# Rescheduling the skill-weight scale estimation: which of gate, up and down use the DVE maximum and which the PE Gram, with the step tables for masks, spreads, casts and pieces

A Trainium2 kernel in raw Bass, reviewed for correctness before it was run.

## The reference

~~~python
import numpy as np
import jax
import jax.numpy as jnp
def _softmax(x, axis=-1):
    return jax.nn.softmax(x, axis=axis)
def _gelu(x):
    return jax.nn.gelu(x, approximate=True)
def _silu(x):
    return jax.nn.silu(x)
def _sigmoid(x):
    return jax.nn.sigmoid(x)
def _layernorm(x, axis=-1, eps=1e-05):
    m = jnp.mean(x, axis=axis, keepdims=True)
    v = jnp.var(x, axis=axis, keepdims=True)
    return (x - m) / jnp.sqrt(v + eps)
def _scatter_add(tgt, idx, src, axis=0):
    return tgt.at[idx].add(src)
def _segment_sum(src, seg, n):
    return jax.ops.segment_sum(src, seg, n)
kernel_name = 'mk_cond_resid_d1_seqx_r8_198ce9'
def setup_inputs(seed: int=0):
    np.random.seed(seed)
    _w = jnp.asarray
    def _rec_inputs():
        import jax
        import jax.numpy as jnp
        _rk = jax.random.key(seed)
        x = 7.22e-05 + 1 * jax.random.normal(jax.random.fold_in(_rk, 1), (32, 128, 128), jnp.float32)
        _lenS = 128 - jax.random.randint(jax.random.fold_in(_rk, 7), (32,), 0, max(1, 128 // 4) + 1, jnp.int32)
        _lenS2 = 128 - jax.random.randint(jax.random.fold_in(_rk, 8), (32,), 0, max(1, 128 // 4) + 1, jnp.int32)
        cond_8 = -0.104238 + 1.01173 * jax.random.normal(jax.random.fold_in(_rk, 11), (32, 8), jnp.float32)
        return (x, cond_8)
    x, cond_8 = _rec_inputs()
    def _L0_cond_setup():
        import jax, jax.numpy as jnp
        import numpy as np
        TOP_K = 2
        NUM_MOE_LAYERS = 12
        def _gemma_mlp(x, gate_w, up_w, down_w):
            g = jnp.einsum('bsh,hi->bsi', x, gate_w)
            u = jnp.einsum('bsh,hi->bsi', x, up_w)
            return jnp.einsum('bsi,ih->bsh', jax.nn.gelu(g, approximate=True) * u, down_w)
        key = jax.random.key(seed)
        ks = jax.random.split(key, 8)
        B, S, H, I, E = (32, 32, 128, 512, 8)
        std = 0.02
        return {'x': jax.random.normal(ks[0], (B, S, H), jnp.float32), 'router_logits': jax.random.normal(ks[1], (B, E), jnp.float32), 'skill_gate': jax.random.normal(ks[2], (E, H, I), jnp.float32) * std, 'skill_up': jax.random.normal(ks[3], (E, H, I), jnp.float32) * std, 'skill_down': jax.random.normal(ks[4], (E, I, H), jnp.float32) * std, 'shared_gate': jax.random.normal(ks[5], (H, I), jnp.float32) * std, 'shared_up': jax.random.normal(ks[6], (H, I), jnp.float32) * std, 'shared_down': jax.random.normal(ks[7], (I, H), jnp.float32) * std}
    _L0_cond_all = _L0_cond_setup()
    _L0_cond_in = {k: v for k, v in _L0_cond_all.items() if k in ('skill_gate', 'skill_up', 'skill_down', 'shared_gate', 'shared_up', 'shared_down')}
    del _L0_cond_all
    return {'x': x, 'cond_8': cond_8, 'L0_cond_skill_gate': _L0_cond_in['skill_gate'], 'L0_cond_skill_up': _L0_cond_in['skill_up'], 'L0_cond_skill_down': _L0_cond_in['skill_down'], 'L0_cond_shared_gate': _L0_cond_in['shared_gate'], 'L0_cond_shared_up': _L0_cond_in['shared_up'], 'L0_cond_shared_down': _L0_cond_in['shared_down']}
def reference(x, cond_8, L0_cond_skill_gate, L0_cond_skill_up, L0_cond_skill_down, L0_cond_shared_gate, L0_cond_shared_up, L0_cond_shared_down):
    import jax
    import jax.numpy as jnp
    def _L0_cond_ref(x, router_logits, skill_gate, skill_up, skill_down, shared_gate, shared_up, shared_down):
        import jax, jax.numpy as jnp
        import numpy as np
        TOP_K = 2
        NUM_MOE_LAYERS = 12
        def _gemma_mlp(x, gate_w, up_w, down_w):
            g = jnp.einsum('bsh,hi->bsi', x, gate_w)
            u = jnp.einsum('bsh,hi->bsi', x, up_w)
            return jnp.einsum('bsi,ih->bsh', jax.nn.gelu(g, approximate=True) * u, down_w)
        B = x.shape[0]
        E = skill_gate.shape[0]
        rw = jax.nn.softmax(router_logits.astype(jnp.float32), axis=-1)
        w, sel = jax.lax.top_k(rw, TOP_K)
        w = w / w.sum(axis=-1, keepdims=True)
        w = w.astype(x.dtype)
        scale = 1.0 / NUM_MOE_LAYERS
        w = scale * w + (1.0 - scale) * jax.lax.stop_gradient(w)
        dense_w = jnp.zeros((B, E), x.dtype).at[jnp.arange(B)[:, None], sel].add(w)
        def step(acc, params):
            g, u, d, we = params
            return (acc + we[:, None, None] * _gemma_mlp(x, g, u, d), None)
        out, _ = jax.lax.scan(step, jnp.zeros_like(x), (skill_gate, skill_up, skill_down, dense_w.T))
        out = out + _gemma_mlp(x, shared_gate, shared_up, shared_down)
        return out
    x = x + _L0_cond_ref(x, cond_8, L0_cond_skill_gate, L0_cond_skill_up, L0_cond_skill_down, L0_cond_shared_gate, L0_cond_shared_up, L0_cond_shared_down)
    return x
_drawn_inputs = setup_inputs
def setup_inputs(seed=0):
    import zlib
    import numpy as np
    out = dict(_drawn_inputs(seed))
    spreads = {}
    factors = {'cond_8': 7.115,
     'L0_cond_skill_gate': 6.409,
     'L0_cond_skill_up': 6.323,
     'L0_cond_skill_down': 6.326,
     'L0_cond_shared_gate': 4.734,
     'L0_cond_shared_up': 4.652,
     'L0_cond_shared_down': 4.649}
    for name, (base, spread) in spreads.items():
        noise = np.random.default_rng([zlib.crc32(name.encode()), seed]).standard_normal(out[name].shape)
        drawn = base * np.exp(spread * noise) if base else spread * noise
        out[name] = jnp.asarray(drawn.astype(out[name].dtype))
    for name, factor in factors.items():
        out[name] = (out[name] * factor).astype(out[name].dtype)
    return out
~~~

## The kernel before

This version passed the check below.

~~~python
from contextlib import ExitStack
import concourse.bass as bass
from concourse import mybir
ALU = mybir.AluOpType
ACT = mybir.ActivationFunctionType
AX = mybir.AxisListType
F32 = mybir.dt.float32
F16 = mybir.dt.float16
BF16 = mybir.dt.bfloat16
I32 = mybir.dt.int32
U32 = mybir.dt.uint32
P = 128
TOP_K = 2
NUM_MOE_LAYERS = 12
EXP_MASK = 0x3F800000
SCALE_FIELD = 204
INV_FIELD = 254 - SCALE_FIELD
ONE_EXP = float(2 ** 23)
HIDDEN_SHIFT = float(2.0 ** -43)
NORM_FLOOR = float(2.0 ** -40)
ROW_FLOOR = NORM_FLOOR / P
def build(nc, xT, cond, skills, shared, outT):
    B, E = cond.shape
    H = xT.shape[0]
    S = xT.shape[1] // B
    W = shared.shape[1]
    I = W // 3
    C = I // P
    GR = 512 // S
    G = B // GR
    GN = GR * S
    assert H == P and S == P and I == GN and C == 4 and G == 8 and E == 8
    GATE, UP, DOWN = 0, 1, 2
    SH = G * C
    SK = B * TOP_K
    STEPS = SH + SK
    LAG = 6
    NH = LAG + 1
    N32 = 4
    XF, XA = 2, 5
    NG = 3
    ctx = ExitStack()
    with ctx:
        def sb(name, shape, dt):
            return ctx.enter_context(nc.sbuf_tensor(name, shape, dt))
        def ps(name, shape, dt=F32):
            return ctx.enter_context(nc.psum_tensor(name, shape, dt))
        def sem(name):
            return ctx.enter_context(nc.semaphore(name))
        xT32 = sb("xT32", [P, B * S], F32)
        x2 = sb("x2", [P, B, 2, S], F16)
        wsh32 = sb("wsh32", [P, W], F32)
        wsh = sb("wsh", [P, 3, 2, I], F16)
        wsk32 = sb("wsk32", [P, 3 * E * I], F32)
        wsk = sb("wsk", [P, 3 * 2 * E * I], F16)
        gel = sb("gel", [P, NG, GN], F32)
        h32 = sb("h32", [P, N32, GN], F32)
        h2 = sb("h2", [P, NH, C, 2, S], F16)
        zeros = sb("zeros", [P, GN], BF16)
        ones = sb("ones", [P, P], BF16)
        ident = sb("ident", [P, P], F32)
        parts = sb("parts", [P, E // 2], F32)
        floor = sb("floor", [P, 3 + XF], BF16)
        diag = sb("diag", [P, P], BF16)
        DC, GC, UC, XC, KC = 0, 1, 2, 3, 3 + G
        NS = 6 + G
        n_all = sb("n_all", [P, NS], F32)
        top = sb("top", [P, NS], F32)
        top2 = sb("top2", [P, NS], BF16)
        e_bits = sb("e_bits", [P, NS], U32)
        s_bits = sb("s_bits", [P, NS], I32)
        i_bits = sb("i_bits", [P, NS], I32)
        sc = s_bits[:, :].bitcast(F32)
        inv = i_bits[:, :].bitcast(F32)
        sh_gate = sb("sh_gate", [P, G], F32)
        sh_factor = sb("sh_factor", [P, G], F32)
        sh_inv = sb("sh_inv", [P, G], F32)
        sk_gate = sb("sk_gate", [P, G], F32)
        sk_factor = sb("sk_factor", [P, B, TOP_K], F32)
        sk_inv = sb("sk_inv", [P, G], F32)
        up_inv = sb("up_inv", [P, 1], F32)
        tmp_g = sb("tmp_g", [P, G], F32)
        tmp_k = sb("tmp_k", [P, 2, G], F32)
        logits = sb("logits", [B, E], F32)
        neg_max = sb("neg_max", [B, 1], F32)
        expv = sb("expv", [B, E], F32)
        expsum = sb("expsum", [B, 1], F32)
        rsum = sb("rsum", [B, 1], F32)
        probs = sb("probs", [B, E], F32)
        top_v = sb("top_v", [B, 8], F32)
        top_i = sb("top_i", [B, 8], U32)
        pair = sb("pair", [B, 1], F32)
        rpair = sb("rpair", [B, 1], F32)
        w_raw = sb("w_raw", [B, TOP_K], F32)
        w_live = sb("w_live", [B, TOP_K], F32)
        route = sb("route", [B, 2 * TOP_K], F32)
        warm = sb("warm", [B, 2], F32)
        ones32 = sb("ones32", [B, P], F32)
        spread = sb("spread", [B, B, 2 * TOP_K], F32)
        wexp = sb("wexp", [P, B, TOP_K], F32)
        PER_WORD = 2 * GR
        digit = sb("digit", [1, G, PER_WORD], F32)
        digits = sb("digits", [1, G, PER_WORD], F32)
        words_f = sb("words_f", [1, G], F32)
        words = sb("words", [1, G], I32)
        g_ps = [ps(f"g_ps{k}", [P, GN]) for k in range(2)]
        u_ps = [ps(f"u_ps{k}", [P, GN]) for k in range(2)]
        o_ps = [ps(f"o_ps{k}", [P, GN]) for k in range(2)]
        n_ps = [ps(f"n_ps{k}", [P, GN]) for k in range(2)]
        cond_in = sem("cond_in")
        x_in = [sem(f"x_in{n}") for n in range(4)]
        sh_in = [sem(f"sh_in{q}") for q in range(3)]
        sk_in = [sem(f"sk_in{q}") for q in range(3)]
        zeros_ok = sem("zeros_ok")
        zeroed = sem("zeroed")
        consts = sem("consts")
        r_negmax = sem("r_negmax")
        r_exp = sem("r_exp")
        r_step = sem("r_step")
        r_spread = sem("r_spread")
        r_routed = sem("r_routed")
        r_wexp = sem("r_wexp")
        r_words = sem("r_words")
        top_ok = sem("top_ok")
        part_ok = sem("part_ok")
        gram_ok = sem("gram_ok")
        diag_ok = sem("diag_ok")
        norm_ok = sem("norm_ok")
        n_red = sem("n_red")
        s_step = sem("s_step")
        scaled = sem("scaled")
        t_step = sem("t_step")
        tab_sh = sem("tab_sh")
        tab_sk = sem("tab_sk")
        x_hi_ok = sem("x_hi_ok")
        x_lo_ok = sem("x_lo_ok")
        sh_hi_ok = sem("sh_hi_ok")
        sh_lo_ok = sem("sh_lo_ok")
        sk_hi_ok = sem("sk_hi_ok")
        sk_lo_ok = sem("sk_lo_ok")
        g_ready = sem("g_ready")
        u_ready = sem("u_ready")
        gelu_ok = sem("gelu_ok")
        h_ok = sem("h_ok")
        hi_ok = sem("hi_ok")
        first_down = sem("first_down")
        lo_ok = sem("lo_ok")
        group_done = sem("group_done")
        row_done = sem("row_done")
        group_added = sem("group_added")
        row_added = sem("row_added")
        stored = sem("stored")
        FIRST, X_NEXT, K_GATE, X_REST, K_UP, K_DOWN = range(6)
        K_OF = (K_GATE, K_UP, K_DOWN)
        GRAMS = (K_GATE, K_UP)
        COLS = [(DC, XC + XF), (XC + XF, XC + XA), (KC, KC + 1), (XC + XA, XC + G), (KC + 1, KC + 2), (KC + 2, KC + 3)]
        def group(t):
            return t // C
        TOP_AT = {1: (2,), 3: (3, 4), 10: (5,), 11: (6,), 12: (7,)}
        TOP_OF = {FIRST: 3 + XF, X_NEXT: 3 + XA, X_REST: 3 + G, K_DOWN: 4 + G}
        PART_AT = {16: 0, 18: 1, 20: 2, 22: 3}
        K_STEPS = [5, 10]
        MASK_AT = {3: X_NEXT, 9: K_GATE, 12: X_REST, 14: K_UP, 23: K_DOWN}
        SPREAD_AT = {4: X_NEXT, 11: K_GATE, 14: X_REST, 16: K_UP, 26: K_DOWN}
        ROUTE_AT = 6
        ROUTED_AT = 11
        TABLE_AT = {4: X_NEXT, 15: X_REST}
        SKILL_TABLES_AT = 27
        X_AT = {3: 0, 5: 2, 8: 3, 11: 4, 15: 5, 19: 6, 23: 7}
        X_NTH = {1: 1} | {j: n + 2 for n, j in enumerate(X_AT.values())}
        EG = 2
        PIECES = {12 + 2 * n: n for n in range(3 * E // EG)}
        def lag(t):
            return 3 if t < 12 else 4 if t < 18 else 5 if t < 24 else LAG
        def down_of(t):
            return t - lag(t)
        def x_part(j, part):
            return x2[:, j * GR:(j + 1) * GR, part, :]
        def x_full(j):
            return xT32[:, j * GN:(j + 1) * GN].rearrange("p (r s) -> p r s", r=GR)
        def piece_of(n):
            kind, g = divmod(n, E // EG)
            w = EG * I
            a = (kind * E // EG + g) * w
            hi, lo = ((2 * kind + part) * E * I + g * w for part in range(2))
            return kind, wsk32[:, a:a + w], wsk[:, hi:hi + w], wsk[:, lo:lo + w]
        wsk_bytes = wsk[:, :].bitcast(mybir.dt.uint8)
        def high_bits(ap):
            return ap.bitcast(BF16).rearrange("p (n two) -> p n two", two=2)[:, :, 1]
        def hidden_hi(t):
            return h2[:, t % NH, :, 0, :]
        def hidden_lo(t):
            return h2[:, t % NH, :, 1, :]
        def hidden_full(t):
            return h32[:, t % N32, :].rearrange("p (c s) -> p c s", c=C)
        block = ctx.enter_context(nc.Block())
        @block.sync
        def _(sp):
            sp.dma_start(logits[:, :], cond).then_inc(cond_in, 16)
            for q in (GATE, UP, DOWN):
                sp.dma_start(wsh32[:, q * I:(q + 1) * I], shared[:, q * I:(q + 1) * I]).then_inc(sh_in[q], 16)
            for n, (a, b) in enumerate(((1, XF), (XF, XA), (XA, G))):
                sp.dma_start(xT32[:, a * GN:b * GN], xT[:, a * GN:b * GN]).then_inc(x_in[1 + n], 16)
            for q in (GATE, UP, DOWN):
                sp.dma_start(wsk32[:, q * E * I:(q + 1) * E * I], skills[:, q * E * I:(q + 1) * E * I]).then_inc(sk_in[q], 16)
            for j in range(G - 1):
                sp.wait_ge(row_added, GR * (j + 1))
                sp.dma_start(outT[:, j * GN:(j + 1) * GN], xT32[:, j * GN:(j + 1) * GN]).then_inc(stored, 16)
            for a, b in ((B - GR, B - 1), (B - 1, B)):
                sp.wait_ge(row_added, b)
                sp.dma_start(outT[:, a * S:b * S], xT32[:, a * S:b * S]).then_inc(stored, 16)
            sp.wait_ge(stored, 16 * (G + 1))
        @block.gpsimd
        def _(pool):
            nc.gpsimd.memset(zeros[:, :], 0.0).then_inc(zeros_ok, 1)
            nc.gpsimd.memset(ones32[:, :], 1.0).then_inc(consts, 1)
            nc.gpsimd.memset(ones[:, :], 1.0).then_inc(consts, 1)
            nc.gpsimd.memset(floor[:, :], ROW_FLOOR).then_inc(consts, 1)
            nc.gpsimd.memset(ident[:, :], 0.0).then_inc(zeroed, 1)
            pool.wait_ge(zeroed, 1)
            nc.gpsimd.affine_select(out=ident[:, :], in_=ident[:, :], compare_op=ALU.not_equal, fill=1.0, base=0,
                                    pattern=[[-1, P]], channel_multiplier=1).then_inc(consts, 1)
            for m in range(PER_WORD):
                last = nc.gpsimd.memset(digit[:, :, m], float(8 ** m))
            last.then_inc(consts, 1)
            def shared_tables(n):
                a, b = (0 if n == FIRST else COLS[n][0] - XC), COLS[n][1] - XC
                nth = (FIRST, X_NEXT, X_REST).index(n) + 1
                pool.wait_ge(scaled, n + 1)
                if n == FIRST:
                    nc.gpsimd.tensor_scalar(up_inv[:, :], inv[:, UC:UC + 1], 1.0 / HIDDEN_SHIFT, None, ALU.mult).then_inc(t_step, 1)
                nc.gpsimd.tensor_scalar(sh_factor[:, a:b], sc[:, XC + a:XC + b], HIDDEN_SHIFT, sc[:, GC:GC + 1], ALU.mult, ALU.mult)
                nc.gpsimd.tensor_scalar(sh_gate[:, a:b], inv[:, XC + a:XC + b], inv[:, GC:GC + 1], None, ALU.mult)
                pool.wait_ge(t_step, nth)
                nc.gpsimd.tensor_scalar(tmp_g[:, a:b], inv[:, XC + a:XC + b], up_inv[:, 0:1], inv[:, DC:DC + 1],
                                        ALU.mult, ALU.mult).then_inc(t_step, 1)
                pool.wait_ge(t_step, nth + 1)
                nc.gpsimd.tensor_tensor(sh_inv[:, a:b], tmp_g[:, a:b], sh_gate[:, a:b], ALU.mult).then_inc(tab_sh, 1)
            def skill_tables():
                ix, sx = inv[:, XC:XC + G], sc[:, XC:XC + G]
                pool.wait_ge(scaled, K_DOWN + 1)
                nc.gpsimd.tensor_scalar(tmp_k[:, 0, :], sx, HIDDEN_SHIFT, sc[:, KC:KC + 1], ALU.mult, ALU.mult)
                nc.gpsimd.tensor_scalar(tmp_k[:, 1, :], ix, inv[:, KC + 1:KC + 2], 1.0 / HIDDEN_SHIFT, ALU.mult, ALU.mult)
                nc.gpsimd.tensor_scalar(sk_gate[:, :], ix, inv[:, KC:KC + 1], inv[:, KC + 2:KC + 3], ALU.mult, ALU.mult).then_inc(t_step, 1)
                pool.wait_ge(t_step, 5)
                nc.gpsimd.tensor_tensor(sk_inv[:, :], tmp_k[:, 1, :], sk_gate[:, :], ALU.mult).then_inc(t_step, 1)
                pool.wait_ge(t_step, 6)
                nc.gpsimd.tensor_scalar(sk_gate[:, :], ix, inv[:, KC:KC + 1], None, ALU.mult)
                pool.wait_ge(r_wexp, 1)
                nc.gpsimd.tensor_tensor(sk_factor[:, :, :].rearrange("p (j r) k -> p j (r k)", r=GR),
                                        tmp_k[:, 0, :].unsqueeze(2).broadcast_to([P, G, GR * TOP_K]),
                                        wexp[:, :, :].rearrange("p (j r) k -> p j (r k)", r=GR), ALU.mult).then_inc(tab_sk, 1)
            shared_tables(FIRST)
            for t in range(C, STEPS):
                pool.wait_ge(hi_ok, t - C + 1)
                if t in X_AT:
                    pool.wait_ge(x_lo_ok, X_NTH[X_AT[t]])
                if t in PIECES:
                    pool.wait_ge(sk_lo_ok, PIECES[t] + 1)
                nc.gpsimd.tensor_tensor(hidden_lo(t), hidden_full(t), hidden_hi(t), ALU.subtract).then_inc(lo_ok, 1)
                if t in TABLE_AT:
                    shared_tables(TABLE_AT[t])
                if t == SKILL_TABLES_AT:
                    skill_tables()
        @block.scalar
        def _(act):
            act.dma_start(xT32[:, 0:GN], xT[:, 0:GN]).then_inc(x_in[0], 16)
            act.wait_ge(consts, 1)
            nc.scalar.activation(warm[:, 0:1], ones32[:, 0:1], ACT.Exp)
            act.wait_ge(r_negmax, 1)
            act.wait_ge(cond_in, 16)
            nc.scalar.activation(expv[:, :], logits[:, :], ACT.Exp, bias=neg_max[:, 0:1],
                                 accum_out=expsum[:, :]).then_inc(r_exp, 1)
            nc.scalar.activation(warm[:, 1:2], ones32[:, 0:1], ACT.Gelu_apprx_tanh)
            def shared_high(q):
                col = (GC, UC, DC)[q]
                nc.scalar.activation(wsh[:, q, 0, :], wsh32[:, q * I:(q + 1) * I], ACT.Copy,
                                     scale=sc[:, col:col + 1]).then_inc(sh_hi_ok, 1)
            def gelu(t):
                act.wait_ge(g_ready, t + 1)
                if t < C:
                    scale = 1.0
                elif t < SH:
                    scale = sh_gate[:, group(t):group(t) + 1]
                else:
                    scale = sk_gate[:, (t - SH) // 8:(t - SH) // 8 + 1]
                nc.scalar.activation(gel[:, t % NG, :], g_ps[t % 2][:, :], ACT.Gelu_apprx_tanh,
                                     scale=scale).then_inc(gelu_ok, 1)
            def cast(t):
                act.wait_ge(h_ok, t + 1)
                nc.scalar.copy(hidden_hi(t), hidden_full(t)).then_inc(hi_ok, 1)
            def x_high(j):
                act.wait_ge(scaled, (FIRST if j < XF else X_NEXT if j < XA else X_REST) + 1)
                nc.scalar.activation(x_part(j, 0), x_full(j), ACT.Copy, scale=sc[:, XC + j:XC + j + 1]).then_inc(x_hi_ok, 1)
            def skill_high(n):
                kind, w, hi, _ = piece_of(n)
                act.wait_ge(scaled, K_OF[kind] + 1)
                nc.scalar.activation(hi, w, ACT.Copy, scale=sc[:, KC + kind:KC + kind + 1]).then_inc(sk_hi_ok, 1)
            for t in range(STEPS):
                if t == C:
                    act.wait_ge(tab_sh, 1)
                if t == 2 * C:
                    act.wait_ge(tab_sh, 2)
                if t == XA * C:
                    act.wait_ge(tab_sh, 3)
                if t == SH:
                    act.wait_ge(tab_sk, 1)
                gelu(t)
                if t == 2:
                    act.wait_ge(scaled, FIRST + 1)
                    shared_high(GATE)
                    x_high(1)
                    shared_high(UP)
                if t == 3:
                    shared_high(DOWN)
                if t > C:
                    cast(t - 1)
                if t in X_AT:
                    x_high(X_AT[t])
                if t in PIECES:
                    skill_high(PIECES[t])
            cast(STEPS - 1)
        @block.vector
        def _(dve):
            def tops(col, src):
                nc.vector.tensor_reduce(top[:, col:col + 1], src, AX.X, ALU.max, apply_absolute_value=True).then_inc(top_ok, 1)
            def top_shared(q):
                dve.wait_ge(sh_in[q], 16)
                tops((GC, UC, DC)[q], wsh32[:, q * I:(q + 1) * I])
            def top_x(j):
                dve.wait_ge(x_in[0 if j == 0 else 1 if j < XF else 2 if j < XA else 3], 16)
                tops(XC + j, xT32[:, j * GN:(j + 1) * GN])
            def part_top(n):
                if n == 0:
                    dve.wait_ge(sk_in[DOWN], 16)
                nc.vector.tensor_reduce(parts[:, n:n + 1], wsk32[:, (2 * E + 2 * n) * I:(2 * E + 2 * n + 2) * I], AX.X, ALU.max,
                                        apply_absolute_value=True).then_inc(part_ok, 1)
            def mask(n):
                a, b = COLS[n]
                if n == K_DOWN:
                    dve.wait_ge(part_ok, E // 2)
                    tops(KC + DOWN, parts[:, :])
                if n not in GRAMS:
                    dve.wait_ge(top_ok, TOP_OF[n])
                    nc.vector.tensor_tensor(top2[:, a:b], top[:, a:b], top[:, a:b], ALU.mult).then_inc(diag_ok, 1)
                else:
                    kind = K_OF.index(n)
                    dve.wait_ge(gram_ok, kind + 1)
                    nc.vector.scalar_tensor_tensor(out=diag[:, :], in0=n_ps[0][:, 0:P], scalar=NORM_FLOOR,
                                                   in1=ident[:, :], op0=ALU.add, op1=ALU.mult).then_inc(diag_ok, 1)
            def scales(n):
                a, b = COLS[n]
                dve.wait_ge(norm_ok, n + 1)
                norm = n_ps[1][:, 0:b - a]
                if n in GRAMS:
                    norm = n_all[:, a:b]
                    nc.vector.tensor_reduce(norm, n_ps[1][:, 0:P], AX.X, ALU.max).then_inc(n_red, 1)
                    dve.wait_ge(n_red, K_OF.index(n) + 1)
                nc.vector.tensor_scalar(e_bits[:, a:b], norm.bitcast(U32), 1, EXP_MASK,
                                        ALU.logical_shift_right, ALU.bitwise_and).then_inc(s_step, 1)
                dve.wait_ge(s_step, n + 1)
                nc.vector.tensor_scalar(i_bits[:, a:b], e_bits[:, a:b], 1.0, INV_FIELD * ONE_EXP, ALU.mult, ALU.add)
                nc.vector.tensor_scalar(s_bits[:, a:b], e_bits[:, a:b], -1.0, SCALE_FIELD * ONE_EXP,
                                        ALU.mult, ALU.add).then_inc(scaled, 1)
                dve.wait_ge(scaled, n + 1)
            def x_low(j):
                dve.wait_ge(x_hi_ok, X_NTH[j])
                nc.vector.scalar_tensor_tensor(out=x_part(j, 1), in0=x_full(j), scalar=sc[:, XC + j:XC + j + 1],
                                               in1=x_part(j, 0), op0=ALU.mult, op1=ALU.subtract).then_inc(x_lo_ok, 1)
            def skill_low(n):
                kind, w, hi, lo = piece_of(n)
                dve.wait_ge(sk_hi_ok, n + 1)
                nc.vector.scalar_tensor_tensor(out=lo, in0=w, scalar=sc[:, KC + kind:KC + kind + 1], in1=hi,
                                               op0=ALU.mult, op1=ALU.subtract).then_inc(sk_lo_ok, 1)
            def shared_low(q, n):
                col = (GC, UC, DC)[q]
                dve.wait_ge(sh_hi_ok, n)
                nc.vector.scalar_tensor_tensor(out=wsh[:, q, 1, :], in0=wsh32[:, q * I:(q + 1) * I],
                                               scalar=sc[:, col:col + 1], in1=wsh[:, q, 0, :],
                                               op0=ALU.mult, op1=ALU.subtract).then_inc(sh_lo_ok, 1)
            def hidden(t):
                if t == C:
                    dve.wait_ge(tab_sh, 1)
                if t == XF * C:
                    dve.wait_ge(tab_sh, 2)
                if t == XA * C:
                    dve.wait_ge(tab_sh, 3)
                if t == SH:
                    dve.wait_ge(tab_sk, 1)
                dve.wait_ge(gelu_ok, t + 1)
                dve.wait_ge(u_ready, t + 1)
                if t < C:
                    nc.vector.tensor_tensor(h32[:, t % N32, :], gel[:, t % NG, :], u_ps[t % 2][:, :], ALU.mult).then_inc(h_ok, 1)
                    return
                if t - N32 < C:
                    dve.wait_ge(first_down, t - N32 + 1)
                else:
                    dve.wait_ge(lo_ok, t - N32 - C + 1)
                if t < SH:
                    factor = sh_factor[:, group(t):group(t) + 1]
                else:
                    b, k = divmod(t - SH, TOP_K)
                    factor = sk_factor[:, b, k:k + 1]
                nc.vector.scalar_tensor_tensor(out=h32[:, t % N32, :], in0=gel[:, t % NG, :], scalar=factor,
                                               in1=u_ps[t % 2][:, :], op0=ALU.mult, op1=ALU.mult).then_inc(h_ok, 1)
            def add_group(n):
                j = group(n * C)
                cols = xT32[:, j * GN:(j + 1) * GN]
                if n == 0:
                    dve.wait_ge(first_down, C)
                else:
                    dve.wait_ge(group_done, n)
                scale = 1.0 if n == 0 else sh_inv[:, j:j + 1]
                nc.vector.scalar_tensor_tensor(out=cols, in0=o_ps[n % 2][:, :], scalar=scale, in1=cols,
                                               op0=ALU.mult, op1=ALU.add).then_inc(group_added, 1)
            def add_row(b):
                cols = xT32[:, b * S:(b + 1) * S]
                dve.wait_ge(row_done, b + 1)
                dve.wait_ge(group_added, 1 + b // GR)
                nc.vector.scalar_tensor_tensor(out=cols, in0=o_ps[b % 2][:, 0:S], scalar=sk_inv[:, b // GR:b // GR + 1],
                                               in1=cols, op0=ALU.mult, op1=ALU.add).then_inc(row_added, 1)
            def probabilities():
                dve.wait_ge(r_exp, 1)
                nc.vector.reciprocal(rsum[:, :], expsum[:, :]).then_inc(r_step, 1)
                dve.wait_ge(r_step, 1)
                nc.vector.tensor_scalar(probs[:, :], expv[:, :], rsum[:, 0:1], None, ALU.mult).then_inc(r_step, 1)
                dve.wait_ge(r_step, 2)
                nc.vector.max(top_v[:, :], probs[:, :]).then_inc(r_step, 1)
                dve.wait_ge(r_step, 3)
                nc.vector.max_index(top_i[:, :], top_v[:, :], probs[:, :]).then_inc(r_step, 1)
                nc.vector.tensor_tensor(pair[:, :], top_v[:, 0:1], top_v[:, 1:2], ALU.add).then_inc(r_step, 1)
            def routing_weights():
                dve.wait_ge(r_step, 5)
                nc.vector.tensor_copy(route[:, TOP_K:], top_i[:, 0:TOP_K]).then_inc(r_step, 1)
                nc.vector.reciprocal(rpair[:, :], pair[:, :]).then_inc(r_step, 1)
                dve.wait_ge(r_step, 7)
                nc.vector.tensor_scalar(w_raw[:, :], top_v[:, 0:TOP_K], rpair[:, 0:1], None, ALU.mult).then_inc(r_step, 1)
                dve.wait_ge(r_step, 8)
                nc.vector.tensor_scalar(w_live[:, :], w_raw[:, :], 1.0 / NUM_MOE_LAYERS, None, ALU.mult).then_inc(r_step, 1)
                dve.wait_ge(r_step, 9)
                nc.vector.scalar_tensor_tensor(out=route[:, 0:TOP_K], in0=w_raw[:, :], scalar=1.0 - 1.0 / NUM_MOE_LAYERS,
                                               in1=w_live[:, :], op0=ALU.mult, op1=ALU.add).then_inc(r_step, 1)
            def routing_spread():
                dve.wait_ge(r_step, 10)
                for q in range(2 * TOP_K):
                    nc.vector.tensor_scalar(spread[:, :, q], ident[0:B, 0:B], route[:, q:q + 1], None, ALU.mult).then_inc(r_spread, 1)
            def routed_tables():
                routed = n_ps[1][:, P:P + 2 * TOP_K * B].rearrange("p (b q) -> p b q", b=B)
                dve.wait_ge(r_routed, 1)
                nc.vector.tensor_copy(wexp[:, :, :], routed[:, :, 0:TOP_K]).then_inc(r_wexp, 1)
                nc.vector.tensor_tensor(digits[:, :, :].rearrange("p j (r k) -> p (j r) k", k=TOP_K), routed[0:1, :, TOP_K:],
                                        digit[:, :, :].rearrange("p j (r k) -> p (j r) k", k=TOP_K), ALU.mult).then_inc(r_words, 1)
                dve.wait_ge(r_words, 1)
                nc.vector.tensor_reduce(words_f[:, :], digits[:, :, :], AX.X, ALU.add).then_inc(r_words, 1)
                dve.wait_ge(r_words, 2)
                nc.vector.tensor_copy(words[:, :], words_f[:, :]).then_inc(r_words, 1)
            dve.wait_ge(cond_in, 16)
            nc.vector.tensor_reduce(neg_max[:, :], logits[:, :], AX.X, ALU.max, negate=True).then_inc(r_negmax, 1)
            dve.wait_ge(consts, 5)
            probabilities()
            for q in (GATE, UP, DOWN):
                top_shared(q)
            top_x(0)
            top_x(1)
            mask(FIRST)
            for t in range(STEPS):
                hidden(t)
                if t - 1 in X_AT:
                    x_low(X_AT[t - 1])
                if t - 1 in PIECES:
                    skill_low(PIECES[t - 1])
                if t == 0:
                    scales(FIRST)
                if t in PART_AT:
                    part_top(PART_AT[t])
                if t in TOP_AT:
                    for j in TOP_AT[t]:
                        top_x(j)
                if t == 2:
                    shared_low(GATE, 1)
                    x_low(1)
                    shared_low(UP, 2)
                if t == C:
                    shared_low(DOWN, 3)
                if t in SPREAD_AT:
                    scales(SPREAD_AT[t])
                if t in MASK_AT:
                    mask(MASK_AT[t])
                if t == C - 1:
                    routing_weights()
                    routing_spread()
                if t == ROUTED_AT:
                    routed_tables()
                if t == 7:
                    add_group(0)
                n, c = divmod(down_of(t - 1), C)
                if c == C - 1 and 1 <= n < G and down_of(t - 1) != down_of(t - 2):
                    add_group(n)
                b, k = divmod(t - SH - LAG - 1, TOP_K)
                if k == TOP_K - 1 and b >= 0:
                    add_row(b)
            for b in range((STEPS - SH - LAG - 1) // TOP_K, B):
                add_row(b)
        @block.tensor
        def _(pe):
            def keep_warm(n):
                for _ in range(n):
                    nc.tensor.matmul(g_ps[1][:, :], zeros[:, 0:P], zeros[:, :], start=True, stop=True)
            def gram(out, src, start):
                n = src.shape[1] // P
                for i in range(n):
                    block_ap = high_bits(src[:, i * P:(i + 1) * P])
                    last = nc.tensor.matmul(out, block_ap, block_ap, start=(start and i == 0), stop=(i == n - 1),
                                            skip_group_check=True)
                return last
            def spread_norms(n):
                a, b = COLS[n]
                pe.wait_ge(diag_ok, n + 1)
                if n not in GRAMS:
                    sums = n_ps[1][:, 0:b - a]
                    nc.tensor.matmul(sums, ones[:, :], floor[:, 0:b - a], start=True, stop=False)
                    nc.tensor.matmul(sums, ones[:, :], top2[:, a:b], start=False, stop=True).then_inc(norm_ok, 1)
                else:
                    nc.tensor.matmul(n_ps[1][:, 0:P], ones[:, :], diag[:, :], start=True, stop=True).then_inc(norm_ok, 1)
            def gate_up_first(c, q):
                out = (g_ps, u_ps)[q][c % 2][:, :]
                if c >= 2:
                    pe.wait_ge(gelu_ok if q == GATE else h_ok, c - 1)
                nc.tensor.matmul(out, wsh32[:, q * I + c * P:q * I + (c + 1) * P], xT32[:, 0:GN],
                                 start=True, stop=True).then_inc((g_ready, u_ready)[q], 1)
            def down_first(c):
                pe.wait_ge(h_ok, c + 1)
                nc.tensor.matmul(o_ps[0][:, :], wsh32[:, DOWN * I + c * P:DOWN * I + (c + 1) * P],
                                 h32[:, c % N32, :], start=(c == 0), stop=(c == C - 1)).then_inc(first_down, 1)
            def half_shared(t, q):
                j, c = group(t), t % C
                xh, xl = x_part(j, 0), x_part(j, 1)
                out = (g_ps, u_ps)[q][t % 2][:, :].rearrange("p (r s) -> p r s", r=GR)
                w_hi, w_lo = (wsh[:, q, part, c * P:(c + 1) * P] for part in range(2))
                pe.wait_ge(gelu_ok if q == GATE else h_ok, t - 1)
                if t == C:
                    pe.wait_ge(sh_lo_ok, q + 1)
                if c == 0 and q == GATE:
                    pe.wait_ge(x_lo_ok, X_NTH[j])
                nc.tensor.matmul(out, w_hi, xh, start=True, stop=False)
                nc.tensor.matmul(out, w_hi, xl, start=False, stop=False)
                nc.tensor.matmul(out, w_lo, xh, start=False, stop=True).then_inc((g_ready, u_ready)[q], 1)
            def down_shared(t):
                n, c = divmod(t, C)
                out = o_ps[n % 2][:, :].rearrange("p (r s) -> p r s", r=GR)
                w_hi, w_lo = (wsh[:, DOWN, part, c * P:(c + 1) * P] for part in range(2))
                if t == C:
                    pe.wait_ge(sh_lo_ok, DOWN + 1)
                if c == 0 and n >= 2:
                    pe.wait_ge(group_added, n - 1)
                pe.wait_ge(lo_ok, t - C + 1)
                nc.tensor.matmul(out, w_hi, hidden_hi(t), start=(c == 0), stop=False)
                nc.tensor.matmul(out, w_hi, hidden_lo(t), start=False, stop=False)
                last = nc.tensor.matmul(out, w_lo, hidden_hi(t), start=False, stop=(c == C - 1))
                if c == C - 1:
                    last.then_inc(group_done, 1)
            def weights(at, kind, part, c):
                return wsk_bytes[:, bass.ds(at + 2 * ((2 * kind + part) * E * I + c * P), 2 * P)].bitcast(F16)
            def half_skill(t, kind, at):
                b = (t - SH) // TOP_K
                xh, xl = x2[:, b, 0, :], x2[:, b, 1, :]
                w_hi, w_lo = ([weights(at, kind, part, c) for c in range(C)] for part in range(2))
                for ap in w_hi + w_lo:
                    pe.lower_ap(ap, for_matmul_weights=True)
                pe.wait_ge(gelu_ok if kind == GATE else h_ok, t - 1)
                for c in range(C):
                    cols = (g_ps, u_ps)[kind][t % 2][:, c * S:(c + 1) * S]
                    nc.tensor.matmul(cols, w_hi[c], xh, start=True, stop=False)
                    nc.tensor.matmul(cols, w_hi[c], xl, start=False, stop=False)
                    last = nc.tensor.matmul(cols, w_lo[c], xh, start=False, stop=True)
                last.then_inc((g_ready, u_ready)[kind], 1)
            def down_skill(t, at):
                b, k = divmod(t - SH, TOP_K)
                out = o_ps[b % 2][:, 0:S]
                w_hi, w_lo = ([weights(at, DOWN, part, c) for c in range(C)] for part in range(2))
                for ap in w_hi + w_lo:
                    pe.lower_ap(ap, for_matmul_weights=True)
                if k == 0 and b >= 2:
                    pe.wait_ge(row_added, b - 1)
                if k == 0 and b < 2:
                    pe.wait_ge(group_added, G - 1 + b)
                pe.wait_ge(lo_ok, t - C + 1)
                for c in range(C):
                    hi, lo = h2[:, t % NH, c, 0, :], h2[:, t % NH, c, 1, :]
                    nc.tensor.matmul(out, w_hi[c], hi, start=(k == 0 and c == 0), stop=False)
                    nc.tensor.matmul(out, w_hi[c], lo, start=False, stop=False)
                    last = nc.tensor.matmul(out, w_lo[c], hi, start=False, stop=(k == TOP_K - 1 and c == C - 1))
                if k == TOP_K - 1:
                    last.then_inc(row_done, 1)
            pe.wait_ge(zeros_ok, 1)
            keep_warm(8)
            pe.wait_ge(x_in[0], 16)
            pe.wait_ge(sh_in[GATE], 16)
            gate_up_first(0, GATE)
            pe.wait_ge(sh_in[UP], 16)
            gate_up_first(0, UP)
            gate_up_first(1, GATE)
            gate_up_first(1, UP)
            pe.wait_ge(consts, 3)
            spread_norms(FIRST)
            gate_up_first(2, GATE)
            gate_up_first(2, UP)
            pe.wait_ge(sh_in[DOWN], 16)
            down_first(0)
            for t in range(2, SH):
                if t >= C:
                    half_shared(t, GATE)
                    if down_of(t) >= C and down_of(t) != down_of(t - 1):
                        down_shared(down_of(t))
                    if t - C < 2:
                        down_first(t - 2)
                    if t in SPREAD_AT:
                        spread_norms(SPREAD_AT[t])
                    half_shared(t, UP)
                elif t == C - 1:
                    gate_up_first(t, GATE)
                    gate_up_first(t, UP)
                    down_first(1)
                for kind in range(2):
                    n = t - K_STEPS[kind]
                    if 0 <= n < 4:
                        if n == 0:
                            pe.wait_ge(sk_in[kind], 16)
                        if n == 0 and kind:
                            pe.wait_ge(diag_ok, K_OF[kind - 1] + 1)
                        a = (kind * E + 2 * n) * I
                        for half in range(2):
                            last = gram(n_ps[0][:, 0:P], wsk32[:, a + half * I:a + (half + 1) * I],
                                        n == 0 and half == 0)
                        if n == 3:
                            last.then_inc(gram_ok, 1)
                if t == ROUTE_AT:
                    pe.wait_ge(r_spread, 2 * TOP_K)
                    pe.wait_ge(s_step, X_NEXT + 1)
                    nc.tensor.matmul(n_ps[1][:, P:P + 2 * TOP_K * B], ones32[:, :], spread[:, :, :].rearrange("p b q -> p (b q)"),
                                     start=True, stop=True).then_inc(r_routed, 1)
            pe.wait_ge(r_words, 3)
            _, word = nc.values_load_multi_w_load_instructions(
                words[0:1, :], engines=[pe.engine], min_val=0, max_val=8 ** PER_WORD - 1,
                skip_runtime_bounds_check_because="eight numbers of 0 to E - 1, three bits each")
            def shifted(t):
                n, m = divmod(t - SH, PER_WORD)
                s = word[n] >> (3 * m)
                pe.lower_val(s)
                return s
            def masked(s):
                e = s & (E - 1)
                pe.lower_val(e)
                return e
            def offset(e):
                a = e * (2 * I)
                pe.lower_val(a)
                return a
            at = {SH: offset(masked(shifted(SH)))}
            for t in range(SH, STEPS):
                if t == SH:
                    pe.wait_ge(sk_lo_ok, 2 * E // EG)
                    pe.wait_ge(x_lo_ok, G)
                more = t + 1 < STEPS
                if more:
                    ahead = shifted(t + 1)
                half_skill(t, GATE, at[t])
                if more:
                    ahead = masked(ahead)
                if more:
                    at[t + 1] = offset(ahead)
                if t - LAG < SH:
                    down_shared(t - LAG)
                else:
                    if t - LAG == SH:
                        pe.wait_ge(sk_lo_ok, 3 * E // EG)
                    down_skill(t - LAG, at[t - LAG])
                half_skill(t, UP, at[t])
            for t in range(STEPS - LAG, STEPS):
                down_skill(t, at[t])
def kernel(x, cond_8, L0_cond_skill_gate, L0_cond_skill_up, L0_cond_skill_down, L0_cond_shared_gate,
           L0_cond_shared_up, L0_cond_shared_down):
    import numpy as np
    import concourse.bacc as bacc
    from concourse.bass_utils import run_bass_kernel_spmd
    x, cond = np.asarray(x), np.ascontiguousarray(cond_8)
    sg, su, sd = np.asarray(L0_cond_skill_gate), np.asarray(L0_cond_skill_up), np.asarray(L0_cond_skill_down)
    hg, hu, hd = np.asarray(L0_cond_shared_gate), np.asarray(L0_cond_shared_up), np.asarray(L0_cond_shared_down)
    B, S, H = x.shape
    E, _, I = sg.shape
    C = I // 128
    xT = np.ascontiguousarray(x.transpose(2, 0, 1).reshape(H, B * S))
    skills = np.ascontiguousarray(np.concatenate(
        [sg.transpose(1, 0, 2).reshape(128, -1), su.transpose(1, 0, 2).reshape(128, -1),
         sd.reshape(E, C, 128, H).transpose(2, 0, 1, 3).reshape(128, -1)], axis=1))
    shared = np.ascontiguousarray(np.concatenate([hg, hu, hd.reshape(C, 128, H).transpose(1, 0, 2).reshape(128, C * H)], axis=1))
    arrays = {"xT": xT, "cond": cond, "skills": skills, "shared": shared}
    nc = bacc.Bacc("TRN2", target_bir_lowering=False, num_devices=1)
    aps = {n: nc.dram_tensor(n, a.shape, mybir.dt.from_np(a.dtype), kind="ExternalInput").ap() for n, a in arrays.items()}
    outT = nc.dram_tensor("outT", xT.shape, F32, kind="ExternalOutput").ap()
    build(nc, aps["xT"], aps["cond"], aps["skills"], aps["shared"], outT)
    got = run_bass_kernel_spmd(nc, [arrays], core_ids=[0]).results[0]["outT"]
    return np.ascontiguousarray(got.reshape(H, B, S).transpose(1, 2, 0))
~~~

## The change

The change takes the skill gate weights' norm bound from a VectorE absolute maximum at steps 5 to 8. The up and down weights now use TensorE Gram matrices at steps 9 to 12 and 14 to 17. The gate scale is then ready earlier, so the fp16 split of the skill weights starts one step sooner, and the skill tables follow at step 23 instead of 27. The step tables are moved to match, and x casts now fall on steps that carry no weight piece.

~~~diff
--- before.py
+++ after.py
@@ -151,26 +151,26 @@
         row_added = sem("row_added")
         stored = sem("stored")
         FIRST, X_NEXT, K_GATE, X_REST, K_UP, K_DOWN = range(6)
         K_OF = (K_GATE, K_UP, K_DOWN)
-        GRAMS = (K_GATE, K_UP)
+        GRAMS = (K_UP, K_DOWN)
         COLS = [(DC, XC + XF), (XC + XF, XC + XA), (KC, KC + 1), (XC + XA, XC + G), (KC + 1, KC + 2), (KC + 2, KC + 3)]
         def group(t):
             return t // C
         TOP_AT = {1: (2,), 3: (3, 4), 10: (5,), 11: (6,), 12: (7,)}
-        TOP_OF = {FIRST: 3 + XF, X_NEXT: 3 + XA, X_REST: 3 + G, K_DOWN: 4 + G}
-        PART_AT = {16: 0, 18: 1, 20: 2, 22: 3}
-        K_STEPS = [5, 10]
-        MASK_AT = {3: X_NEXT, 9: K_GATE, 12: X_REST, 14: K_UP, 23: K_DOWN}
-        SPREAD_AT = {4: X_NEXT, 11: K_GATE, 14: X_REST, 16: K_UP, 26: K_DOWN}
+        TOP_OF = {FIRST: 3 + XF, X_NEXT: 3 + XA, X_REST: 4 + G, K_GATE: 4 + XA}
+        PART_AT = {5: (GATE, 0), 6: (GATE, 1), 7: (GATE, 2), 8: (GATE, 3)}
+        K_STEPS = {K_UP: 9, K_DOWN: 14}
+        MASK_AT = {3: X_NEXT, 8: K_GATE, 12: X_REST, 13: K_UP, 18: K_DOWN}
+        SPREAD_AT = {4: X_NEXT, 10: K_GATE, 14: X_REST, 15: K_UP, 20: K_DOWN}
         ROUTE_AT = 6
         ROUTED_AT = 11
         TABLE_AT = {4: X_NEXT, 15: X_REST}
-        SKILL_TABLES_AT = 27
-        X_AT = {3: 0, 5: 2, 8: 3, 11: 4, 15: 5, 19: 6, 23: 7}
+        SKILL_TABLES_AT = 23
+        X_AT = {3: 0, 5: 2, 8: 3, 12: 4, 16: 5, 20: 6, 24: 7}
         X_NTH = {1: 1} | {j: n + 2 for n, j in enumerate(X_AT.values())}
         EG = 2
-        PIECES = {12 + 2 * n: n for n in range(3 * E // EG)}
+        PIECES = {11 + 2 * n: n for n in range(3 * E // EG)}
         def lag(t):
             return 3 if t < 12 else 4 if t < 18 else 5 if t < 24 else LAG
         def down_of(t):
             return t - lag(t)
@@ -329,24 +329,24 @@
                 tops((GC, UC, DC)[q], wsh32[:, q * I:(q + 1) * I])
             def top_x(j):
                 dve.wait_ge(x_in[0 if j == 0 else 1 if j < XF else 2 if j < XA else 3], 16)
                 tops(XC + j, xT32[:, j * GN:(j + 1) * GN])
-            def part_top(n):
+            def part_top(kind, n):
                 if n == 0:
-                    dve.wait_ge(sk_in[DOWN], 16)
-                nc.vector.tensor_reduce(parts[:, n:n + 1], wsk32[:, (2 * E + 2 * n) * I:(2 * E + 2 * n + 2) * I], AX.X, ALU.max,
-                                        apply_absolute_value=True).then_inc(part_ok, 1)
+                    dve.wait_ge(sk_in[kind], 16)
+                nc.vector.tensor_reduce(parts[:, n:n + 1], wsk32[:, (kind * E + 2 * n) * I:(kind * E + 2 * n + 2) * I],
+                                        AX.X, ALU.max, apply_absolute_value=True).then_inc(part_ok, 1)
             def mask(n):
                 a, b = COLS[n]
-                if n == K_DOWN:
+                if n in K_OF and n not in GRAMS:
+                    kind = K_OF.index(n)
                     dve.wait_ge(part_ok, E // 2)
-                    tops(KC + DOWN, parts[:, :])
+                    tops(KC + kind, parts[:, :])
                 if n not in GRAMS:
                     dve.wait_ge(top_ok, TOP_OF[n])
                     nc.vector.tensor_tensor(top2[:, a:b], top[:, a:b], top[:, a:b], ALU.mult).then_inc(diag_ok, 1)
                 else:
-                    kind = K_OF.index(n)
-                    dve.wait_ge(gram_ok, kind + 1)
+                    dve.wait_ge(gram_ok, GRAMS.index(n) + 1)
                     nc.vector.scalar_tensor_tensor(out=diag[:, :], in0=n_ps[0][:, 0:P], scalar=NORM_FLOOR,
                                                    in1=ident[:, :], op0=ALU.add, op1=ALU.mult).then_inc(diag_ok, 1)
             def scales(n):
                 a, b = COLS[n]
@@ -354,9 +354,9 @@
                 norm = n_ps[1][:, 0:b - a]
                 if n in GRAMS:
                     norm = n_all[:, a:b]
                     nc.vector.tensor_reduce(norm, n_ps[1][:, 0:P], AX.X, ALU.max).then_inc(n_red, 1)
-                    dve.wait_ge(n_red, K_OF.index(n) + 1)
+                    dve.wait_ge(n_red, GRAMS.index(n) + 1)
                 nc.vector.tensor_scalar(e_bits[:, a:b], norm.bitcast(U32), 1, EXP_MASK,
                                         ALU.logical_shift_right, ALU.bitwise_and).then_inc(s_step, 1)
                 dve.wait_ge(s_step, n + 1)
                 nc.vector.tensor_scalar(i_bits[:, a:b], e_bits[:, a:b], 1.0, INV_FIELD * ONE_EXP, ALU.mult, ALU.add)
@@ -471,9 +471,9 @@
                     skill_low(PIECES[t - 1])
                 if t == 0:
                     scales(FIRST)
                 if t in PART_AT:
-                    part_top(PART_AT[t])
+                    part_top(*PART_AT[t])
                 if t in TOP_AT:
                     for j in TOP_AT[t]:
                         top_x(j)
                 if t == 2:
@@ -620,19 +620,19 @@
                 elif t == C - 1:
                     gate_up_first(t, GATE)
                     gate_up_first(t, UP)
                     down_first(1)
-                for kind in range(2):
-                    n = t - K_STEPS[kind]
+                for batch in GRAMS:
+                    kind = K_OF.index(batch)
+                    n = t - K_STEPS[batch]
                     if 0 <= n < 4:
                         if n == 0:
                             pe.wait_ge(sk_in[kind], 16)
-                        if n == 0 and kind:
-                            pe.wait_ge(diag_ok, K_OF[kind - 1] + 1)
+                        if n == 0 and batch == K_DOWN:
+                            pe.wait_ge(diag_ok, K_UP + 1)
                         a = (kind * E + 2 * n) * I
                         for half in range(2):
-                            last = gram(n_ps[0][:, 0:P], wsk32[:, a + half * I:a + (half + 1) * I],
-                                        n == 0 and half == 0)
+                            last = gram(n_ps[0][:, 0:P], wsk32[:, a + half * I:a + (half + 1) * I], n == 0 and half == 0)
                         if n == 3:
                             last.then_inc(gram_ok, 1)
                 if t == ROUTE_AT:
                     pe.wait_ge(r_spread, 2 * TOP_K)
~~~

## The check

The check is the build for the chip, then a run in the instruction-level simulator with its race detector on. The run must end, and the outputs must be finite and agree with the reference within bounds. The ways it can end:

A. it passes
B. a data race: two accesses to the same memory (SBUF, PSUM or DRAM) that nothing orders, a PSUM bank conflict among them
C. a semaphore race: a wait that different increments can meet, or an increment or clear that is not ordered with a wait and can change what the wait sees
D. deadlock or hang: instructions wait on each other for ever, whether the build finds the cycle, the simulator stops, or the run times out
E. NaN or inf turns up in an output or on the way
F. wrong values: finite, but they differ from the reference by more than the check allows
G. a read of memory that was never written or still holds another tile's data, or an access out of bounds
H. the build refuses the kernel: no space, an operand or instruction that the hardware rules do not allow, or a check of the builder such as low-precision accumulation
I. the chip stops the program with an error

## The review, before the run

**Counters against the new batch order.** All match.
- `top_ok`: 5 before the loop, 6 at t=1, 8 at t=3, 9 from `tops(KC + kind, ...)` at t=8, and 12 after t=12. `TOP_OF` asks for 5, 8, 9 (`4 + XA`) and 12 (`4 + G`).
- `diag_ok`: masks run at pre-loop, 3, 8, 12, 13 and 18, in batch order 0 to 5.
- `part_ok`: four parts at t=5..8, emitted before the t=8 mask.
- `gram_ok` and `n_red`: both now use `GRAMS.index(n) + 1`, giving 1 for up and 2 for down.
- `scaled`, `s_step`, `norm_ok`: scales run at 0, 4, 10, 14, 15 and 20, in batch order.

**`n_ps[0]` (Grams).** Up Grams run at PE t=9..12 and DVE reads them at t=13 after `gram_ok`. Down Grams start at t=14 behind `pe.wait_ge(diag_ok, K_UP + 1)`, so the read is finished. Safe.

**`diag`.** It is rewritten by the mask at t=18. DVE has already waited on `norm_ok` 5 at t=15, so PE's read is done. Safe.

**`n_ps[1]` (spread norms).** PE writes columns from 0 in `spread_norms(n)` and DVE reads them in `scales(n)`. The only guard against overwriting an unread batch is `pe.wait_ge(diag_ok, n + 1)`. That works only if `mask(n+1)` follows `scales(n)` in the DVE stream. Per pair:
- scales FIRST t=0, mask X_NEXT t=3: good.
- scales X_NEXT t=4, mask K_GATE t=8: good. The route matmul at t=6 also waits on `s_step`.
- scales K_GATE t=10, `routed_tables` t=11, mask X_REST t=12: good.
- scales X_REST t=14, mask K_UP **t=13**: reversed.
- scales K_UP t=15, mask K_DOWN t=18: good.

In the old tables both entries of the reversed pair sat at t=14, and the loop body calls `scales` before `mask`. Now `diag_ok` reaches 5 before DVE has read the X_REST norms.

On PE, `spread_norms(X_REST)` at t=14 writes `n_ps[1][:, 0:3]`. At t=15 `spread_norms(K_UP)` writes `n_ps[1][:, 0:P]` behind a wait that is already met.

Other waits on PE before that write could supply the missing order:
- `half_shared(14, UP)` needs `h_ok` 13, which is `hidden(12)`.
- The t=14 Gram needs `diag_ok` 5, which is DVE t=13.
- `half_shared(15, GATE)` needs `gelu_ok` 14, which is `gelu(13)`.
- `down_shared(11)` needs `lo_ok` 8. Pool's t=11 step needs `sk_lo_ok` 1, which is DVE t=12. With c=3 there is no `group_added` wait.
- `half_shared(15, UP)` comes after the spread.

None of these reaches the `e_bits` instruction of `scales(X_REST)`.

The window is real in time too. After `u_ready` 15, PE has eight 128-column Gram matmuls and six 512-column ones before the write, about 1.7 µs. DVE first runs `hidden(14)` and then `skill_low(1)` over 1024 fp32 elements, about 1.8 µs, before it reads. The Trainium skill's PSUM page also calls a TensorE write against a VectorE read of one bank and quadrant a collision. If the write lands first, X_REST takes its exponents from up-weight norms.

**x pipeline.** `x_low` for j=4..7 falls at DVE 13, 17, 21 and 25. PE needs them at 16, 20, 24 and 28. `X_NTH` follows the `X_AT` order. `add_group(j)` rewrites `xT32` after `x_low(j)`. Safe.

**Pieces.** They sit at t=11..33, odd steps. The first needs `scaled` 3 (t=10), up at 19 needs 5 (t=15), and down at 27 needs 6 (t=20). PE's waits for 8 and 12 at t=32 and t=38 are met by DVE t=26 and t=34.

**Deadlock.** Pool's table wait at t=23 needs DVE t=20, which needs `lo_ok` 13 and `tab_sh` 3 from Pool, both raised before t=23. No cycle found.

**Numerics and shapes.** The gate bound changes by a small factor. `sc` and `inv` come from the same bits, so they stay consistent. `KC`, `top2` and `floor` indices are in range and written before use.

**Least trusted place:** `MASK_AT` 13 for K_UP against `SPREAD_AT` 14 for X_REST, over `n_ps[1]`.

A 6%, B 86%, C 1%, D 2%, E 1%, F 2%, G 1%, H 1%, I 0%

Forecast: B

## The result

The version failed with a data race.

~~~text
PsumBankConflict: PSUM bank conflict (core 0): PE WRITE(n_ps1) and the earlier DVE READ(n_ps1) both use PSUM bank 7, partitions 0-31, and nothing orders them: the earlier instruction is DVE instruction #77 and engine PE is only synchronized with DVE instructions through #74. Two engines may not access one 2048-byte PSUM bank within the same 32-partition quadrant at the same time, reads included and whether or not their bytes overlap (here partitions 0-127 on DVE and 0-127 on PE): the bank is one single-ported RAM per partition and the hardware does not arbitrate. On trn2 the NEFF runs to completion and NRT reports TRAINIUM_NC_ERROR_TYPE_PSUM_COLLISION (NRT_EXEC_COMPLETED_WITH_ERR, code 1004), a colliding read can return corrupted data and a colliding Activation or DVE write is mostly dropped; measured for every pairing of a PE write, an Activation read or write and a DVE read or write in one block, clean across quadrants and across banks. Order the two with a semaphore wait, or put them on different banks. (neuron-cc's scheduler fences such pairs, in a pass concourse does not run; Tile serializes the accesses to each PSUM bank.)
Prior Instruction I-942 : DVE TensorScalarPtr wait:S[norm_ok]>=4 out=[dt.uint32@e_bits_set+8:[[14, 128], [1, 3]]] in=[dt.uint32@n_ps1_set:[[512, 128], [1, 3]], 1, 1065353216] op0=AluOpType.logical_shift_right reverse0=False op1=AluOpType.bitwise_and reverse1=False apply_transpose=False is_tensor_scalar_addr=False is_scalar_tensor_tensor=False is_tensor_tensor_scan=False negate_second_output=False  update:S[s_step]++1
Current Instruction I-1651 :  PE Matmult wait:S[diag_ok]>=5 out=[dt.float32@n_ps1_set:[[512, 128], [1, 128]]] in=[dt.bfloat16@diag_set:[[128, 128], [1, 128]], dt.bfloat16@ones_set:[[128, 128], [1, 128]]] start_tensor_calc=True stop_tensor_calc=True tile_size=(128, 128) tile_position=(0, 0)  update:S[norm_ok]++1
~~~

## The repair

A later version passed the same check. Against the failing version:

~~~diff
--- before.py
+++ after.py
@@ -159,13 +159,13 @@
         TOP_AT = {1: (2,), 3: (3, 4), 10: (5,), 11: (6,), 12: (7,)}
         TOP_OF = {FIRST: 3 + XF, X_NEXT: 3 + XA, X_REST: 4 + G, K_GATE: 4 + XA}
         PART_AT = {5: (GATE, 0), 6: (GATE, 1), 7: (GATE, 2), 8: (GATE, 3)}
-        K_STEPS = {K_UP: 9, K_DOWN: 14}
-        MASK_AT = {3: X_NEXT, 8: K_GATE, 12: X_REST, 13: K_UP, 18: K_DOWN}
-        SPREAD_AT = {4: X_NEXT, 10: K_GATE, 14: X_REST, 15: K_UP, 20: K_DOWN}
+        K_STEPS = {K_UP: 9, K_DOWN: 16}
+        MASK_AT = {3: X_NEXT, 8: K_GATE, 12: X_REST, 14: K_UP, 20: K_DOWN}
+        SPREAD_AT = {4: X_NEXT, 10: K_GATE, 14: X_REST, 16: K_UP, 22: K_DOWN}
         ROUTE_AT = 6
         ROUTED_AT = 11
         TABLE_AT = {4: X_NEXT, 15: X_REST}
-        SKILL_TABLES_AT = 23
+        SKILL_TABLES_AT = 24
         X_AT = {3: 0, 5: 2, 8: 3, 12: 4, 16: 5, 20: 6, 24: 7}
         X_NTH = {1: 1} | {j: n + 2 for n, j in enumerate(X_AT.values())}
         EG = 2
~~~

## Which parts matter

Each of these was run through the same check:

- only the part of the repair at lines 162 to 164 (from `K_STEPS = {K_UP: 9, K_DOWN: 14}`) of the failing version: passed the check
- only the part of the repair at lines 168 to 168 (from `SKILL_TABLES_AT = 23`) of the failing version: failed with a data race, as before

## Why

The fault is an order between two step tables:

- `MASK_AT = {3: X_NEXT, 8: K_GATE, 12: X_REST, 13: K_UP, 18: K_DOWN}`
- `SPREAD_AT = {4: X_NEXT, 10: K_GATE, 14: X_REST, 15: K_UP, 20: K_DOWN}`

All spread norms share `n_ps[1]`. PE writes a batch there in `spread_norms(n)`, and DVE reads it in `scales(n)`. Before writing, PE's only explicit guard is `pe.wait_ge(diag_ok, n + 1)`, and `mask(n)` raises `diag_ok`. That wait protects the previous batch only if `mask(n)` comes after `scales(n - 1)` in the DVE stream.

In the old tables K_UP's mask and X_REST's scales were both at t=14, and the loop body tests `if t in SPREAD_AT:` before `if t in MASK_AT:`. The change moved the mask to 13 and left the scales at 14, so the fifth `diag_ok` increment precedes the X_REST read.

The message names this pair. The earlier instruction waits `S[norm_ok]>=4`, which is batch 3, X_REST. It writes three columns at `e_bits_set+8`, which is `XC + XA` = 8. The PE matmul waits `S[diag_ok]>=5`, takes `diag` and writes 128 columns, so it is `spread_norms(K_UP)` at PE t=15.

Counting DVE instructions from the first `tensor_reduce` as 1:

- 12 precede the loop.
- `routed_tables` and `add_group(1)` bring t=11 to 67.
- t=12 ends at 71.
- t=13 has `hidden(13)` 72, `x_low(4)` 73 and the K_UP mask 74.
- t=14 has `hidden(14)` 75, `skill_low(1)` 76 and the X_REST `e_bits` read 77.

PE is therefore ordered through the mask at #74, while the read is #77, exactly as the tool says. The other waits PE passes before that write (`h_ok`, `gelu_ok`, `lo_ok`) reach no further.

In the repair, the run of lines 162 to 164 alone passed. The run of `SKILL_TABLES_AT` alone failed as before, so that line has nothing to do with the fault. Within the three lines, `14: K_UP` in `MASK_AT` is what restores the order. In trip 14, `scales(X_REST)` now runs first and waits on `s_step` and `scaled`, so its read is complete before the mask raises `diag_ok` to 5. This is a real ordering and does not merely silence the checker.

Moving only that entry from 13 to 14 should be enough (not run). With `K_STEPS = {K_UP: 9, K_DOWN: 14}` kept, PE's t=14 Gram would wait for DVE's t=14 mask. That mask needs only PE work placed before the Gram, so it would be a stall and not a cycle. The later K_DOWN entries and the K_UP spread at 16 read as pacing around the later mask; the pair for K_DOWN, scales K_UP at 15 and mask K_DOWN at 18, was already in order.

The evidence does not show wrong values. In the simulated run the read was the earlier access, and the objection is that nothing orders the two. No run separates the entries inside lines 162 to 164.

## On a chip

Yes, if the two accesses overlap. By the Trainium skill's PSUM page, a TensorE write and a VectorE read of one bank and quadrant at the same time raise the collision error (status 1004) and can corrupt the read. If the write came first, X_REST would take its exponents from K_UP's norms, which follows from the code. `sc` and `inv` would still come from the same bits, so whether the outputs would then leave the bounds is not shown, and neither is whether the timing on silicon would bring either case about.

## The review in hindsight

The review was right on the letter, the buffer and the pair of table entries. The deciding step was to state the condition hidden in the guard, "That works only if `mask(n+1)` follows `scales(n)` in the DVE stream", and then to check every adjacent pair of batches, which exposed "scales X_REST t=14, mask K_UP **t=13**: reversed".

It then closed the way out by following the other waits on compute engines that PE passes between the X_REST write and this one. Its "`diag_ok` 5, which is DVE t=13" is the same frontier that the tool prints as #74.

The time estimate, 1.7 µs against 1.8 µs, was not needed and was not confirmed: in the simulated run the read came before the write. The missing order alone was enough for the checker.

## What to carry to other kernels

When a buffer is reused under a semaphore that some other instruction raises, write down the program order and the completion waits that the guard relies on, and recheck them for every adjacent pair of uses whenever a schedule table moves. Matching counts are not enough: here the increment totals still fitted, while the increment came ahead of the read it had stood behind. Two events in the same trip may be ordered only by their place in the loop body, so moving one of them a single step can remove the protection. For PSUM, apply this per bank and quadrant, reads included.
